# A change to a kernel

A Trainium2 kernel in Tile. Each change is traced through the code before it is run; then its result is given, and at the end why.

## The inputs

The reference program's inputs, by name, type and shape:

~~~text
x: float32 [64, 256, 256]
ctx_1024: float32 [64, 120, 256]
g_xattn: float32 [2]
g_ffn: float32 [2]
L0_xattn_Wq: float32 [1024, 256]
L0_xattn_Wk: float32 [1024, 256]
L0_xattn_Wv: float32 [1024, 256]
L0_xattn_Wo: float32 [256, 1024]
L0_xattn_bo: float32 [256]
L0_ffn_gate_w: float32 [256, 8]
L0_ffn_gate_b: float32 [8]
L0_ffn_expert_w: float32 [8, 256, 256]
L0_ffn_expert_b: float32 [8, 256]
L1_xattn_wq: float32 [256, 256]
L1_xattn_bq: float32 [256]
L1_xattn_wk: float32 [256, 256]
L1_xattn_bk: float32 [256]
L1_xattn_wv: float32 [256, 256]
L1_xattn_bv: float32 [256]
L1_xattn_wo: float32 [256, 256]
L1_xattn_bo: float32 [256]
L1_ffn_router_indices: int32 [512, 2]
L1_ffn_routing_weights: float32 [512, 8]
L1_ffn_gate_up_proj: float32 [8, 256, 512]
L1_ffn_gate_up_proj_bias: float32 [8, 512]
L1_ffn_down_proj: float32 [8, 256, 256]
L1_ffn_down_proj_bias: float32 [8, 256]
~~~

## The kernel

This version passes the check below.

~~~python
from contextlib import ExitStack
from itertools import product
import concourse.bass as bass
import concourse.tile as tile
from concourse import mybir
from concourse.masks import make_identity
from concourse._compat import with_exitstack
F32 = mybir.dt.float32
I32 = mybir.dt.int32
AF = mybir.ActivationFunctionType
ALU = mybir.AluOpType
AX = mybir.AxisListType
P = 128
D = 256
NQ = 256
NK = 120
NB = 2
NT = NB * NQ // P
TOK = NB * NQ
CTX = NB * NK
H0, D0 = 16, 64
H1, D1 = 16, 16
NC0 = H0 * D0 // P
NE = 8
VW = 2 * D1
EPS = 1e-5
THRESHOLD = 0.1
ALPHA = 1.702
LIMIT = 7.0
@with_exitstack
def kernel_body(
    ctx: ExitStack,
    tc: tile.TileContext,
    x,
    ctxT,
    g,
    wqT0,
    wkT0,
    wvT0,
    woT0,
    bo0,
    gate_w,
    gate_b,
    expert_w,
    expert_b,
    wq1,
    bq1,
    wk1,
    bk1,
    wv1,
    bv1,
    wo1,
    bo1,
    ridx,
    rw,
    gu_w,
    gu_b,
    dn_w,
    dn_b,
    out,
    n_groups,
):
    nc = tc.nc
    PSUM = bass.MemoryType.PSUM
    const = ctx.enter_context(tc.tile_pool(name="const", bufs=1))
    wp = ctx.enter_context(tc.tile_pool(name="weights", bufs=1))
    xp = ctx.enter_context(tc.tile_pool(name="x", bufs=3))
    cp = ctx.enter_context(tc.tile_pool(name="ctx", bufs=3))
    lnp = ctx.enter_context(tc.tile_pool(name="ln", bufs=2))
    xnp = ctx.enter_context(tc.tile_pool(name="xn", bufs=1))
    t4 = ctx.enter_context(tc.tile_pool(name="t4", bufs=4))
    qp = ctx.enter_context(tc.tile_pool(name="q", bufs=2))
    kp = ctx.enter_context(tc.tile_pool(name="k", bufs=2))
    vp = ctx.enter_context(tc.tile_pool(name="v", bufs=2))
    exp_f = ctx.enter_context(tc.tile_pool(name="exp_f", bufs=4))
    exp_b = ctx.enter_context(tc.tile_pool(name="exp_b", bufs=4))
    atp = ctx.enter_context(tc.tile_pool(name="attnT", bufs=8))
    aop = ctx.enter_context(tc.tile_pool(name="ao", bufs=1))
    bdp = ctx.enter_context(tc.tile_pool(name="bd", bufs=2))
    sm = ctx.enter_context(tc.tile_pool(name="small", bufs=4))
    ps_s = ctx.enter_context(tc.tile_pool(name="ps_s", bufs=2, space=PSUM))
    ps_m = ctx.enter_context(tc.tile_pool(name="ps_m", bufs=4, space=PSUM))
    def mm_psum():
        return ps_m.tile([P, 512], F32, tag="mm", name="mm")
    def t_psum():
        return ps_m.tile([P, 512], F32, tag="mm", name="tp")
    xv = x.rearrange("(b p c) d -> p b (c d)", p=P, c=NQ // P)
    ov = out.rearrange("(b p c) d -> p b (c d)", p=P, c=NQ // P)
    ctxv = ctxT.rearrange("(k p) n -> p k n", p=P)
    def load_group(gi):
        xt = xp.tile([P, NT, D], F32, tag="x", name="xt")
        nc.sync.dma_start(
            out=xt.rearrange("p (b c) d -> p b (c d)", b=NB),
            in_=xv[:, gi * NB : (gi + 1) * NB, :],
        )
        ct = cp.tile([P, 2, CTX], F32, tag="ct", name="ct")
        nc.sync.dma_start(out=ct, in_=ctxv[:, :, gi * CTX : (gi + 1) * CTX])
        return xt, ct
    first = load_group(0)
    def weight(ap, name, k):
        n = ap.shape[-1]
        t = wp.tile([P, k, n], F32, tag=name, name=name)
        nc.sync.dma_start(out=t, in_=ap.rearrange("(k p) n -> p k n", p=P))
        return t
    def rows(ap, name):
        n = ap.shape[-1]
        t = const.tile([P, n], F32, tag=name, name=name)
        nc.sync.dma_start(out=t, in_=ap.partition_broadcast(P))
        return t
    def plain(ap, name, dtype=F32):
        t = const.tile(list(ap.shape), dtype, tag=name, name=name)
        nc.sync.dma_start(out=t, in_=ap)
        return t
    ident = const.tile([P, P], F32, tag="ident", name="ident")
    make_identity(nc, ident)
    mhalf = const.tile([P, NT], F32, tag="mhalf", name="mhalf")
    nc.gpsimd.memset(mhalf, -0.5)
    wk0_s = weight(wkT0, "wk0", 2)
    wv0_s = weight(wvT0, "wv0", 2)
    wq0_s = weight(wqT0, "wq0", 2)
    g_s = rows(g, "g")
    bo0_s = rows(bo0, "bo0")
    wo0_s = weight(woT0, "wo0", NC0)
    gw_s = weight(gate_w, "gw", 2)
    gb_s = rows(gate_b, "gb")
    ew_s = wp.tile([P, 2, NE, D], F32, tag="ew", name="ew")
    for k in range(2):
        nc.sync.dma_start(
            out=ew_s[:, k], in_=expert_w[:, k * P : (k + 1) * P, :].rearrange("e p n -> p e n")
        )
    def padded(ap, name):
        t = const.tile([P, ap.shape[-1]], F32, tag=name, name=name)
        nc.gpsimd.memset(t, 0.0)
        nc.sync.dma_start(out=t[: ap.shape[0], :], in_=ap)
        return t
    eb_s = padded(expert_b, "eb")
    wT = const.tile([P, TOK], F32, tag="wT", name="wT")
    nc.gpsimd.memset(wT, 0.0)
    wq1_s = weight(wq1, "wq1", 2)
    wk1_s = weight(wk1, "wk1", 2)
    wv1_s = weight(wv1, "wv1", 2)
    wo1_s = weight(wo1, "wo1", 2)
    bq1_s = plain(bq1, "bq1")
    bk1_s = plain(bk1, "bk1")
    bv1_s = rows(bv1, "bv1")
    bo1_s = rows(bo1, "bo1")
    tg = const.tile([P, 4], F32, tag="tg", name="tg")
    nc.scalar.activation(tg, g_s, AF.Tanh)
    tg_x0, tg_x1, tg_f0, tg_f1 = (tg[:, i : i + 1] for i in range(4))
    nc.vector.tensor_scalar(bo0_s, bo0_s, tg_x0, None, ALU.mult)
    nc.vector.tensor_scalar(bo1_s, bo1_s, tg_x1, None, ALU.mult)
    hmask8 = const.tile([P, 8], F32, tag="hmask8", name="hmask8")
    nc.gpsimd.memset(hmask8, 1.0)
    nc.gpsimd.affine_select(
        out=hmask8, in_=hmask8, compare_op=ALU.is_ge, fill=0.0,
        base=0, pattern=[[-D1, 8]], channel_multiplier=1,
    )
    nc.gpsimd.affine_select(
        out=hmask8, in_=hmask8, compare_op=ALU.is_ge, fill=0.0,
        base=D1 - 1, pattern=[[D1, 8]], channel_multiplier=-1,
    )
    hmask = const.tile([P, 2], F32, tag="hmask", name="hmask")
    nc.gpsimd.tensor_tensor(hmask, hmask8[:, 0:2], hmask8[:, 2:4], ALU.add)
    nc.gpsimd.tensor_tensor(hmask, hmask, hmask8[:, 4:6], ALU.add)
    nc.gpsimd.tensor_tensor(hmask, hmask, hmask8[:, 6:8], ALU.add)
    vsp = []
    for i in range(2):
        t = const.tile([NK, NB, H1 // 2, 2 * VW], F32, tag=f"vsp{i}", name=f"vsp{i}")
        nc.gpsimd.memset(t, 0.0)
        vsp.append(t)
    def layernorm_T(xt):
        st = lnp.tile([P, NT, 6], F32, tag="st", name="st")
        mv = lnp.tile([P, NT, 2], F32, tag="mv", name="mv")
        for t in range(NT):
            nc.vector.bn_stats(out=st[:, t, :], in_=xt[:, t, :])
            nc.vector.bn_aggr(out=mv[:, t, :], in_=st[:, t, :])
        rstd = lnp.tile([P, NT], F32, tag="rstd", name="rstd")
        nc.gpsimd.tensor_scalar(rstd, mv[:, :, 1], EPS, None, ALU.add)
        nc.gpsimd.tensor_tensor(rstd, rstd, mhalf, ALU.pow)
        yield 0.5
        xn = xnp.tile([P, NT, D], F32, tag="xn", name="xn")
        for t in range(NT):
            nc.vector.tensor_scalar(
                xn[:, t, :], xt[:, t, :], mv[:, t, 0:1], rstd[:, t : t + 1],
                ALU.subtract, ALU.mult,
            )
        yield 0.5
        xnT = t4.tile([P, 2, TOK], F32, tag="t4", name="xnT")
        for k in range(2):
            tp = t_psum()
            for t in range(NT):
                nc.tensor.transpose(
                    tp[:, t * P : (t + 1) * P], xn[:, t, k * P : (k + 1) * P], ident
                )
            nc.scalar.copy(xnT[:, k, :], tp)
            yield 0.5
        return xnT
    def softmax(sp, scale, pool):
        sv = sp[:, :, : 4 * NK].rearrange("p j (c n) -> p j c n", n=NK)
        mx = sm.tile([P, 2, 4], F32, tag="mx", name="mx")
        nc.vector.tensor_reduce(mx, sv, AX.X, ALU.max)
        ex = pool.tile([P, 2, 4, NK], F32, tag="ex", name="ex")
        nc.vector.tensor_tensor(
            ex, sv, mx.unsqueeze(3).to_broadcast([P, 2, 4, NK]), ALU.subtract
        )
        nc.scalar.activation(ex, ex, AF.Exp, scale=scale)
        s = sm.tile([P, 2, 4], F32, tag="sum", name="sum")
        nc.vector.tensor_reduce(s, ex, AX.X, ALU.add)
        nc.vector.reciprocal(s, s)
        nc.gpsimd.tensor_tensor(
            ex, ex, s.unsqueeze(3).to_broadcast([P, 2, 4, NK]), ALU.mult
        )
        return ex
    def score_psum():
        return [ps_s.tile([P, 2, 512], F32, tag="sp", name="sp") for _ in range(2)]
    def transposed(blocks):
        tp = t_psum()
        for o, block in enumerate(blocks):
            nc.tensor.transpose(tp[:NK, o * P : (o + 1) * P], block, ident)
        aT = atp.tile([NK, 2, NQ], F32, tag="aT", name="aT")
        nc.scalar.copy(aT.rearrange("p j n -> p (j n)"), tp[:NK, :])
        return aT
    def project_out(xt, ts, aoT, w, n, gate):
        ps = mm_psum()
        for i in range(2):
            for c in range(n):
                nc.tensor.matmul(
                    ps[:, i * D : (i + 1) * D],
                    lhsT=aoT[:, c, i * P : (i + 1) * P],
                    rhs=w[:, c, :],
                    start=(c == 0),
                    stop=(c == n - 1),
                )
            if n > 2 and i == 0:
                yield 0.43 * n
        xs = xt[:, ts : ts + 2, :].rearrange("p t d -> p (t d)")
        nc.vector.scalar_tensor_tensor(xs, ps, gate, xs, ALU.mult, ALU.add)
        yield 0.43 * n
    def add_bias(xt, gated_bias):
        nc.gpsimd.tensor_tensor(
            xt, xt, gated_bias.unsqueeze(1).to_broadcast([P, NT, D]), ALU.add
        )
    def context0(ct):
        kT = kp.tile([P, NC0, CTX], F32, tag="kT", name="kT", bufs=1)
        for c2 in range(NC0 // 2):
            ps = mm_psum()
            for i in range(2):
                c = c2 * 2 + i
                for k in range(2):
                    nc.tensor.matmul(
                        ps[:, i * CTX : (i + 1) * CTX],
                        lhsT=wk0_s[:, k, c * P : (c + 1) * P],
                        rhs=ct[:, k, :],
                        start=(k == 0),
                        stop=(k == 1),
                    )
            nc.scalar.copy(
                kT[:, c2 * 2 : c2 * 2 + 2, :].rearrange("p c n -> p (c n)"), ps[:, : 2 * CTX]
            )
            yield 1.6
        vs = []
        for b in range(NB):
            v = vp.tile([NK, H0 * D0], F32, tag="v0", name="v0")
            for n in range(2):
                ps = mm_psum()
                for k in range(2):
                    nc.tensor.matmul(
                        ps[:NK, :],
                        lhsT=ct[:, k, b * NK : (b + 1) * NK],
                        rhs=wv0_s[:, k, n * 512 : (n + 1) * 512],
                        start=(k == 0),
                        stop=(k == 1),
                    )
                nc.scalar.copy(v[:, n * 512 : (n + 1) * 512], ps[:NK, :])
                yield 1.7
            vs.append(v)
        return kT, vs
    def attention0(xt, xnT, kT, vs):
        nch = NC0 // 2
        def queries(b, hf):
            qT = qp.tile([P, nch, NQ], F32, tag="qT", name="qT")
            for c2 in range(nch // 2):
                ps = mm_psum()
                for i in range(2):
                    c = hf * nch + c2 * 2 + i
                    for k in range(2):
                        nc.tensor.matmul(
                            ps[:, i * NQ : (i + 1) * NQ],
                            lhsT=wq0_s[:, k, c * P : (c + 1) * P],
                            rhs=xnT[:, k, b * NQ : (b + 1) * NQ],
                            start=(k == 0),
                            stop=(k == 1),
                        )
                nc.scalar.copy(
                    qT[:, c2 * 2 : c2 * 2 + 2, :].rearrange("p c n -> p (c n)"), ps
                )
                yield 1.7
            return qT
        def scores(b, hf, qT):
            sps = score_psum()
            for u in (1, 0):
                for i in range(2):
                    ci = u * 2 + i
                    for t, j in product(range(2), range(2)):
                        o = (t * 2 + i) * NK
                        r = slice(j * D0, (j + 1) * D0)
                        nc.tensor.matmul(
                            sps[u][:, j, o : o + NK],
                            lhsT=qT[r, ci, t * P : (t + 1) * P],
                            rhs=kT[r, hf * nch + ci, b * NK : (b + 1) * NK],
                            start=True,
                            stop=True,
                        )
            exs = {u: softmax(sps[u], D0**-0.5, exp_f) for u in (1, 0)}
            yield 1.8
            return exs
        def attend(b, hf, exs, aoT):
            aTs = {}
            for c in reversed(range(nch)):
                ex = exs[c // 2]
                aTs[c] = transposed(
                    [ex[:, j, t * 2 + c % 2, :] for j in range(2) for t in range(2)]
                )
                yield 0.45
            pss = [mm_psum() for _ in range(nch // 2)]
            for c in range(nch):
                for j in range(2):
                    h = 2 * (hf * nch + c) + j
                    nc.tensor.matmul(
                        pss[c // 2][j * D0 : (j + 1) * D0, c % 2 * NQ : (c % 2 + 1) * NQ],
                        lhsT=vs[b][:, h * D0 : (h + 1) * D0],
                        rhs=aTs[c][:, j, :],
                        start=True,
                        stop=True,
                    )
            for c2 in range(nch // 2):
                c = hf * nch + c2 * 2
                nc.scalar.copy(
                    aoT[:, c : c + 2, :], pss[c2].rearrange("p (i n) -> p i n", i=2)
                )
            yield 2.2
        def finish(b, hf, exs):
            yield from attend(b, hf, exs, aoT[b])
            if hf == 1:
                yield from project_out(xt, b * 2, aoT[b], wo0_s, NC0, tg_x0)
        add_bias(xt, bo0_s)
        aoT = {}
        before = None
        for b in range(NB):
            aoT[b] = aop.tile([P, NC0, NQ], F32, tag="ao0", name="ao0")
            for hf in range(2):
                qT = yield from queries(b, hf)
                exs = yield from scores(b, hf, qT)
                if before is not None:
                    yield from finish(*before)
                before = (b, hf, exs)
        yield from finish(*before)
    def add_weighted_bias(xt, w, bias):
        tp = t_psum()
        for t in range(NT):
            nc.tensor.transpose(tp[:NE, t * P : (t + 1) * P], w[:, t, :], ident)
        nc.scalar.copy(wT[:NE, :], tp[:NE, :])
        yield 0.5
        for tt in range(NT // 2):
            ps = mm_psum()
            for i in range(2):
                t = tt * 2 + i
                nc.tensor.matmul(
                    ps[:, i * D : (i + 1) * D],
                    lhsT=wT[:, t * P : (t + 1) * P],
                    rhs=bias,
                    start=True,
                    stop=True,
                )
            xs = xt[:, tt * 2 : tt * 2 + 2, :].rearrange("p t d -> p (t d)")
            nc.vector.tensor_tensor(xs, ps, xs, ALU.add)
            yield 0.9
    def ffn0(xt):
        xnT = yield from layernorm_T(xt)
        ps = mm_psum()
        for t in range(NT):
            for k in range(2):
                nc.tensor.matmul(
                    ps[:, t * NE : (t + 1) * NE],
                    lhsT=xnT[:, k, t * P : (t + 1) * P],
                    rhs=gw_s[:, k, :],
                    start=(k == 0),
                    stop=(k == 1),
                )
        full = [P, NT, NE]
        w = sm.tile(full, F32, tag="w", name="w")
        s = sm.tile([P, NT], F32, tag="ws", name="ws")
        z = sm.tile([P, NT], F32, tag="wz", name="wz")
        wide = s.unsqueeze(2).to_broadcast(full)
        nc.vector.tensor_tensor(
            w, ps[:, : NT * NE].rearrange("p (t e) -> p t e", t=NT),
            gb_s.unsqueeze(1).to_broadcast(full), ALU.add,
        )
        nc.vector.tensor_reduce(s, w, AX.X, ALU.max)
        nc.vector.tensor_tensor(w, w, wide, ALU.subtract)
        nc.scalar.activation(w, w, AF.Exp)
        yield 1.8
        nc.vector.tensor_reduce(s, w, AX.X, ALU.add)
        nc.vector.reciprocal(s, s)
        nc.vector.tensor_tensor(w, w, wide, ALU.mult)
        nc.vector.scalar_tensor_tensor(w, w, THRESHOLD, w, ALU.is_ge, ALU.mult)
        nc.vector.tensor_reduce(s, w, AX.X, ALU.add)
        nc.vector.tensor_scalar(z, s, 0.0, None, ALU.is_equal)
        nc.vector.tensor_tensor(s, s, z, ALU.add)
        nc.vector.reciprocal(s, s)
        nc.vector.tensor_tensor(w, w, wide, ALU.mult)
        nc.vector.tensor_scalar(w, w, tg_f0, None, ALU.mult)
        yield 1.0
        for t in range(NT):
            for e2 in range(NE // 2):
                ps = mm_psum()
                for k in range(2):
                    nc.tensor.matmul(
                        ps,
                        lhsT=xnT[:, k, t * P : (t + 1) * P],
                        rhs=ew_s[:, k, e2 * 2 : e2 * 2 + 2, :].rearrange("p e n -> p (e n)"),
                        start=(k == 0),
                        stop=(k == 1),
                    )
                for i in range(2):
                    e = e2 * 2 + i
                    nc.vector.scalar_tensor_tensor(
                        xt[:, t, :], ps[:, i * D : (i + 1) * D], w[:, t, e : e + 1],
                        xt[:, t, :], ALU.mult, ALU.add,
                    )
                yield 1.7
            if t == 0:
                yield from add_weighted_bias(xt, w, eb_s)
    def context1(ct, v):
        ps = mm_psum()
        for m in range(2):
            for k in range(2):
                nc.tensor.matmul(
                    ps[:, m * CTX : (m + 1) * CTX],
                    lhsT=wk1_s[:, k, m * P : (m + 1) * P],
                    rhs=ct[:, k, :],
                    start=(k == 0),
                    stop=(k == 1),
                )
        kT = kp.tile([P, 2, CTX], F32, tag="kT1", name="kT1", bufs=1)
        for m in range(2):
            nc.scalar.activation(
                kT[:, m, :], ps[:, m * CTX : (m + 1) * CTX], AF.Identity,
                bias=bk1_s[:, m : m + 1],
            )
        yield 1.6
        ps = mm_psum()
        for b in range(NB):
            for k in range(2):
                nc.tensor.matmul(
                    ps[:NK, b * D : (b + 1) * D],
                    lhsT=ct[:, k, b * NK : (b + 1) * NK],
                    rhs=wv1_s[:, k, :],
                    start=(k == 0),
                    stop=(k == 1),
                )
        pv = ps[:NK, :].rearrange("p (b r i d) -> p b r i d", b=NB, i=2, d=D1)
        bv = bv1_s[:NK, :].rearrange("p (r i d) -> p r i d", i=2, d=D1)
        for i in range(2):
            for b in range(NB):
                o = i * (VW + D1)
                nc.vector.tensor_tensor(
                    v[:, b, :, o : o + D1], pv[:, b, :, i, :], bv[:, :, i, :], ALU.add
                )
        yield 1.7
        return kT
    def attention1(xt, kT, v):
        xnT = yield from layernorm_T(xt)
        qT = t4.tile([P, 2, TOK], F32, tag="t4", name="qT1")
        for m in range(2):
            ps = mm_psum()
            for k in range(2):
                nc.tensor.matmul(
                    ps,
                    lhsT=wq1_s[:, k, m * P : (m + 1) * P],
                    rhs=xnT[:, k, :],
                    start=(k == 0),
                    stop=(k == 1),
                )
            nc.scalar.activation(qT[:, m, :], ps, AF.Identity, bias=bq1_s[:, m : m + 1])
            yield 1.7
        aoT = t4.tile([P, 2, TOK], F32, tag="t4", name="ao1")
        add_bias(xt, bo1_s)
        def scores(b, m):
            kbd = bdp.tile([P, 2, NK], F32, tag="kbd", name="kbd")
            nc.gpsimd.tensor_tensor(
                kbd,
                kT[:, m, b * NK : (b + 1) * NK].unsqueeze(1).to_broadcast([P, 2, NK]),
                hmask.unsqueeze(2).to_broadcast([P, 2, NK]),
                ALU.mult,
            )
            sps = score_psum()
            for t in range(2):
                o = b * NQ + t * P
                for r in range(4):
                    rows = slice(r * VW, (r + 1) * VW)
                    nc.tensor.matmul(
                        sps[r // 2][:, r % 2, t * 2 * NK : (t + 1) * 2 * NK],
                        lhsT=qT[rows, m, o : o + P],
                        rhs=kbd[rows].rearrange("p h n -> p (h n)"),
                        start=True,
                        stop=True,
                    )
            exs = [softmax(sp, D1**-0.5, exp_b) for sp in sps]
            yield 1.0
            return exs
        def attend(b, m, exs):
            aTs = []
            for r in range(4):
                ex = exs[r // 2]
                aTs.append(
                    transposed([ex[:, r % 2, t * 2 + i, :] for i in range(2) for t in range(2)])
                )
                yield 0.45
            ps = mm_psum()
            for i in range(2):
                for r in reversed(range(4)):
                    nc.tensor.matmul(
                        ps[r * VW : (r + 1) * VW, :NQ],
                        lhsT=v[:, b, m * 4 + r, i * VW : (i + 1) * VW],
                        rhs=aTs[r][:, i, :],
                        start=(i == 0),
                        stop=(i == 1),
                    )
            nc.scalar.copy(aoT[:, m, b * NQ : (b + 1) * NQ], ps[:, :NQ])
            yield 1.2
        def finish(b, m, exs):
            yield from attend(b, m, exs)
            if m == 1:
                yield from project_out(
                    xt, b * 2, aoT[:, :, b * NQ : (b + 1) * NQ], wo1_s, 2, tg_x1
                )
        before = None
        for b in range(NB):
            for m in range(2):
                exs = yield from scores(b, m)
                if before is not None:
                    yield from finish(*before)
                before = (b, m, exs)
        yield from finish(*before)
    def ffn1(xt):
        shape = [P, NT, NE]
        idx = sm.tile([P, NT, 2], I32, tag="idx", name="idx", bufs=1)
        rws = sm.tile(shape, F32, tag="rws", name="rws", bufs=1)
        for b in range(NB):
            tb = slice(b * NQ, (b + 1) * NQ)
            nc.sync.dma_start(
                out=idx[:, b * 2 : b * 2 + 2, :], in_=ridx[tb, :].rearrange("(p c) k -> p c k", p=P)
            )
            nc.sync.dma_start(
                out=rws[:, b * 2 : b * 2 + 2, :], in_=rw[tb, :].rearrange("(p c) e -> p c e", p=P)
            )
        gub_s = plain(gu_b, "gub")
        dnb_s = padded(dn_b, "dnb")
        lane_i = sm.tile([P, NE], I32, tag="lane_i", name="lane_i", bufs=1)
        nc.gpsimd.iota(lane_i, pattern=[[1, NE]], base=0, channel_multiplier=0)
        lane = sm.tile([P, NE], F32, tag="lane", name="lane", bufs=1)
        nc.vector.tensor_copy(lane, lane_i)
        idxf = sm.tile([P, NT, 2], F32, tag="idxf", name="idxf", bufs=1)
        nc.vector.tensor_copy(idxf, idx)
        w = sm.tile(shape, F32, tag="w1", name="w1", bufs=1)
        hit = sm.tile(shape, F32, tag="hit", name="hit", bufs=1)
        for k, o in enumerate((w, hit)):
            nc.vector.tensor_tensor(
                o, lane.unsqueeze(1).to_broadcast(shape),
                idxf[:, :, k : k + 1].to_broadcast(shape), ALU.is_equal,
            )
        nc.vector.tensor_tensor(w, w, hit, ALU.add)
        nc.vector.tensor_tensor(w, w, rws, ALU.mult)
        nc.vector.tensor_scalar(w, w, tg_f1, None, ALU.mult)
        xnT = yield from layernorm_T(xt)
        yield from add_weighted_bias(xt, w, dnb_s)
        for e in range(NE):
            gu = exp_b.tile([P, 2, 2, D], F32, tag="ex", name="gu")
            nc.sync.dma_start(out=gu, in_=gu_w[e].rearrange("(k p) s n -> p k s n", p=P))
            dn = cp.tile([P, 2, D], F32, tag="ct", name="dn")
            nc.sync.dma_start(out=dn, in_=dn_w[e].rearrange("(k p) n -> p k n", p=P))
            hT = t4.tile([P, 2, TOK], F32, tag="t4", name="hT")
            for m in range(2):
                pss = []
                for s in range(2):
                    ps = mm_psum()
                    for k in range(2):
                        nc.tensor.matmul(
                            ps,
                            lhsT=gu[:, k, s, m * P : (m + 1) * P],
                            rhs=xnT[:, k, :],
                            start=(k == 0),
                            stop=(k == 1),
                        )
                    pss.append(ps)
                gate = atp.tile([P, TOK], F32, tag="aT", name="gate")
                up = atp.tile([P, TOK], F32, tag="aT", name="up")
                sig = atp.tile([P, TOK], F32, tag="aT", name="sig")
                nc.vector.tensor_scalar(
                    gate, pss[0], gub_s[:, e, 0, m : m + 1], LIMIT, ALU.add, ALU.min
                )
                nc.vector.tensor_scalar(
                    up, pss[1], gub_s[:, e, 1, m : m + 1], LIMIT, ALU.add, ALU.min
                )
                nc.vector.tensor_scalar(up, up, -LIMIT, 1.0, ALU.max, ALU.add)
                nc.scalar.activation(sig, gate, AF.Sigmoid, scale=ALPHA)
                nc.vector.tensor_tensor(gate, gate, sig, ALU.mult)
                nc.vector.tensor_tensor(hT[:, m, :], up, gate, ALU.mult)
                yield 3.4
            for tt in range(NT // 2):
                ps = mm_psum()
                for i in range(2):
                    t = tt * 2 + i
                    for m in range(2):
                        nc.tensor.matmul(
                            ps[:, i * D : (i + 1) * D],
                            lhsT=hT[:, m, t * P : (t + 1) * P],
                            rhs=dn[:, m, :],
                            start=(m == 0),
                            stop=(m == 1),
                        )
                for i in range(2):
                    t = tt * 2 + i
                    nc.vector.scalar_tensor_tensor(
                        xt[:, t, :], ps[:, i * D : (i + 1) * D], w[:, t, e : e + 1],
                        xt[:, t, :], ALU.mult, ALU.add,
                    )
                yield 1.7
    def front(xt, ct):
        xnT = yield from layernorm_T(xt)
        kT, vs = yield from context0(ct)
        yield from attention0(xt, xnT, kT, vs)
    def back(gi, xt, ct):
        kT = yield from context1(ct, vsp[gi % 2])
        yield from ffn0(xt)
        yield from attention1(xt, kT, vsp[gi % 2])
        if gi == 0:
            yield from ffn1(xt)
        nc.sync.dma_start(
            out=ov[:, gi * NB : (gi + 1) * NB, :],
            in_=xt.rearrange("p (b c) d -> p b (c d)", b=NB),
        )
    def together(*stages):
        live = [[0.0, i, g, total] for i, (g, total) in enumerate(stages)]
        while live:
            s = min(live)
            try:
                s[0] += next(s[2]) / s[3]
            except StopIteration:
                live.remove(s)
    FRONT, BACK, FIRST = 66.0, 63.0, 105.0
    loaded = {0: first}
    for gi in range(n_groups + 1):
        stages = []
        if gi + 1 < n_groups:
            loaded[gi + 1] = load_group(gi + 1)
        if gi > 0:
            stages.append((back(gi - 1, *loaded.pop(gi - 1)), FIRST if gi == 1 else BACK))
        if gi < n_groups:
            stages.append((front(*loaded[gi]), FRONT))
        together(*stages)
def _laid_out(i):
    import numpy as np
    c = np.ascontiguousarray
    a = {k: np.asarray(v) for k, v in i.items()}
    def columns(v):
        return c(v.reshape(-1, P).T)
    gu = a["L1_ffn_gate_up_proj"]
    gub = a["L1_ffn_gate_up_proj_bias"]
    return {
        "x": c(a["x"].reshape(-1, D)),
        "ctxT": c(a["ctx_1024"].reshape(-1, D).T),
        "g": np.concatenate([a["g_xattn"], a["g_ffn"]]),
        "wqT0": c(a["L0_xattn_Wq"].T),
        "wkT0": c(a["L0_xattn_Wk"].T),
        "wvT0": c(a["L0_xattn_Wv"].T),
        "woT0": c(a["L0_xattn_Wo"].T),
        "bo0": c(a["L0_xattn_bo"]),
        "gate_w": c(a["L0_ffn_gate_w"]),
        "gate_b": c(a["L0_ffn_gate_b"]),
        "expert_w": c(a["L0_ffn_expert_w"]),
        "expert_b": c(a["L0_ffn_expert_b"]),
        "wq1": c(a["L1_xattn_wq"]),
        "bq1": columns(a["L1_xattn_bq"]),
        "wk1": c(a["L1_xattn_wk"]),
        "bk1": columns(a["L1_xattn_bk"]),
        "wv1": c(a["L1_xattn_wv"]),
        "bv1": c(a["L1_xattn_bv"]),
        "wo1": c(a["L1_xattn_wo"]),
        "bo1": c(a["L1_xattn_bo"]),
        "ridx": c(a["L1_ffn_router_indices"]),
        "rw": c(a["L1_ffn_routing_weights"]),
        "gu_w": c(gu.reshape(NE, D, D, 2).transpose(0, 1, 3, 2)),
        "gu_b": c(gub.reshape(NE, 2, P, 2).transpose(2, 0, 3, 1)),
        "dn_w": c(a["L1_ffn_down_proj"]),
        "dn_b": c(a["L1_ffn_down_proj_bias"]),
    }
def _program(arrays, n_tokens, n_groups):
    import concourse.bacc as bacc
    nc = bacc.Bacc("TRN2", target_bir_lowering=False, num_devices=1)
    args = [
        nc.dram_tensor(f"in_{k}", v.shape, mybir.dt.from_np(v.dtype), kind="ExternalInput").ap()
        for k, v in arrays.items()
    ]
    args.append(nc.dram_tensor("out_x", (n_tokens, D), F32, kind="ExternalOutput").ap())
    with tile.TileContext(nc) as tc:
        kernel_body(tc, *args, n_groups=n_groups)
    return nc
def kernel(**inputs):
    from concourse.bass_utils import run_bass_kernel_spmd
    arrays = _laid_out(inputs)
    n = arrays["x"].shape[0]
    nc = _program(arrays, n, n // TOK)
    r = run_bass_kernel_spmd(nc, [{f"in_{k}": v for k, v in arrays.items()}], core_ids=[0])
    return r.results[0]["out_x"].reshape(n // NQ, NQ, D)
~~~

## The check

Each version is built for the chip and then run in the instruction-level simulator with its race detector on. The run must end, and the outputs must be finite and agree with the reference within bounds. A version can fail by a data race, a semaphore race, a deadlock, NaN or inf, wrong values, a read of memory that it has not written, or a refusal by the build. The simulator fills memory that was never written with NaN and refuses most reads of bytes that still belong to an earlier tile. Tile gives a tile its slot at its first write; tiles of one tag take their slots in the order in which the code first writes them, while other ready work may be reordered; a deadlock over slots is found when the kernel is built. The race detector takes semaphore waits and drains, with what follows from them, as order. Queue order serves between TensorE's matmuls and transposes, except in the row-tile case below; on another engine it does not order a compute instruction's write after an earlier compute instruction's read, whatever the distance. It also counts as data races, when nothing orders them, two engines on one PSUM bank and 32-partition quadrant, reads included; two matmuls from different row tiles of one tiling mode into one bank and quadrant; and two Pool instructions in which different Q7 cores both read or both write the same 16 partitions, the cores being counted from each operand's start partition. A wait on an engine's compute instruction covers its earlier compute instructions. Most reads of SBUF or PSUM bytes last written under another tensor's name are refused, padding included.

## Change 1, to the kernel above

~~~diff
--- before.py
+++ after.py
@@ -23,6 +23,7 @@
 NC0 = H0 * D0 // P
 NE = 8
 VW = 2 * D1
+EW = 32
 EPS = 1e-5
 THRESHOLD = 0.1
 ALPHA = 1.702
@@ -64,16 +65,16 @@
     PSUM = bass.MemoryType.PSUM
     const = ctx.enter_context(tc.tile_pool(name="const", bufs=1))
     wp = ctx.enter_context(tc.tile_pool(name="weights", bufs=1))
-    xp = ctx.enter_context(tc.tile_pool(name="x", bufs=3))
-    cp = ctx.enter_context(tc.tile_pool(name="ctx", bufs=3))
+    xp = ctx.enter_context(tc.tile_pool(name="x", bufs=4))
+    cp = ctx.enter_context(tc.tile_pool(name="ctx", bufs=4))
     lnp = ctx.enter_context(tc.tile_pool(name="ln", bufs=2))
-    xnp = ctx.enter_context(tc.tile_pool(name="xn", bufs=1))
-    t4 = ctx.enter_context(tc.tile_pool(name="t4", bufs=4))
-    qp = ctx.enter_context(tc.tile_pool(name="q", bufs=2))
+    xnp = ctx.enter_context(tc.tile_pool(name="xn", bufs=3))
+    t4 = ctx.enter_context(tc.tile_pool(name="t4", bufs=5))
+    qp = ctx.enter_context(tc.tile_pool(name="q", bufs=3))
     kp = ctx.enter_context(tc.tile_pool(name="k", bufs=2))
     vp = ctx.enter_context(tc.tile_pool(name="v", bufs=2))
     exp_f = ctx.enter_context(tc.tile_pool(name="exp_f", bufs=4))
-    exp_b = ctx.enter_context(tc.tile_pool(name="exp_b", bufs=4))
+    exp_b = ctx.enter_context(tc.tile_pool(name="exp_b", bufs=3))
     atp = ctx.enter_context(tc.tile_pool(name="attnT", bufs=8))
     aop = ctx.enter_context(tc.tile_pool(name="ao", bufs=1))
     bdp = ctx.enter_context(tc.tile_pool(name="bd", bufs=2))
@@ -96,7 +97,9 @@
         ct = cp.tile([P, 2, CTX], F32, tag="ct", name="ct")
         nc.sync.dma_start(out=ct, in_=ctxv[:, :, gi * CTX : (gi + 1) * CTX])
         return xt, ct
-    first = load_group(0)
+    order = list(range(1, n_groups))
+    order.insert(max(len(order) - 2, 0), 0)
+    first = load_group(order[0])
     def weight(ap, name, k):
         n = ap.shape[-1]
         t = wp.tile([P, k, n], F32, tag=name, name=name)
@@ -121,21 +124,27 @@
     g_s = rows(g, "g")
     bo0_s = rows(bo0, "bo0")
     wo0_s = weight(woT0, "wo0", NC0)
-    gw_s = weight(gate_w, "gw", 2)
-    gb_s = rows(gate_b, "gb")
+    gw_s = wp.tile([P, 2, EW], F32, tag="gw", name="gw")
+    nc.gpsimd.memset(gw_s, 0.0)
+    nc.sync.dma_start(out=gw_s[:, :, :NE], in_=gate_w.rearrange("(k p) n -> p k n", p=P))
+    gb_s = const.tile([P, 1], F32, tag="gb", name="gb")
+    nc.gpsimd.memset(gb_s, 0.0)
+    for t in range(NT):
+        nc.sync.dma_start(out=gb_s[t * EW : t * EW + NE, :], in_=gate_b)
     ew_s = wp.tile([P, 2, NE, D], F32, tag="ew", name="ew")
     for k in range(2):
         nc.sync.dma_start(
             out=ew_s[:, k], in_=expert_w[:, k * P : (k + 1) * P, :].rearrange("e p n -> p e n")
         )
-    def padded(ap, name):
-        t = const.tile([P, ap.shape[-1]], F32, tag=name, name=name)
+    def strips(ap, name):
+        t = const.tile([P, 2, D], F32, tag=name, name=name)
         nc.gpsimd.memset(t, 0.0)
-        nc.sync.dma_start(out=t[: ap.shape[0], :], in_=ap)
-        return t
-    eb_s = padded(expert_b, "eb")
-    wT = const.tile([P, TOK], F32, tag="wT", name="wT")
-    nc.gpsimd.memset(wT, 0.0)
+        for i in range(NT):
+            nc.sync.dma_start(out=t[i * EW : i * EW + NE, i % 2, :], in_=ap)
+        return t.rearrange("p i d -> p (i d)")
+    eb_s = strips(expert_b, "eb")
+    w_s = const.tile([P, NT, EW], F32, tag="w_s", name="w_s")
+    nc.gpsimd.memset(w_s, 0.0)
     wq1_s = weight(wq1, "wq1", 2)
     wk1_s = weight(wk1, "wk1", 2)
     wv1_s = weight(wv1, "wv1", 2)
@@ -278,7 +287,7 @@
     def attention0(xt, xnT, kT, vs):
         nch = NC0 // 2
         def queries(b, hf):
-            qT = qp.tile([P, nch, NQ], F32, tag="qT", name="qT")
+            qTs = []
             for c2 in range(nch // 2):
                 ps = mm_psum()
                 for i in range(2):
@@ -291,12 +300,12 @@
                             start=(k == 0),
                             stop=(k == 1),
                         )
-                nc.scalar.copy(
-                    qT[:, c2 * 2 : c2 * 2 + 2, :].rearrange("p c n -> p (c n)"), ps
-                )
+                qT = qp.tile([P, 2, NQ], F32, tag="qT", name="qT")
+                nc.scalar.copy(qT.rearrange("p c n -> p (c n)"), ps)
+                qTs.append(qT)
                 yield 1.7
-            return qT
-        def scores(b, hf, qT):
+            return qTs
+        def scores(b, hf, qTs):
             sps = score_psum()
             for u in (1, 0):
                 for i in range(2):
@@ -306,7 +315,7 @@
                         r = slice(j * D0, (j + 1) * D0)
                         nc.tensor.matmul(
                             sps[u][:, j, o : o + NK],
-                            lhsT=qT[r, ci, t * P : (t + 1) * P],
+                            lhsT=qTs[u][r, i, t * P : (t + 1) * P],
                             rhs=kT[r, hf * nch + ci, b * NK : (b + 1) * NK],
                             start=True,
                             stop=True,
@@ -349,55 +358,51 @@
         for b in range(NB):
             aoT[b] = aop.tile([P, NC0, NQ], F32, tag="ao0", name="ao0")
             for hf in range(2):
-                qT = yield from queries(b, hf)
-                exs = yield from scores(b, hf, qT)
+                qTs = yield from queries(b, hf)
+                exs = yield from scores(b, hf, qTs)
                 if before is not None:
                     yield from finish(*before)
                 before = (b, hf, exs)
         yield from finish(*before)
     def add_weighted_bias(xt, w, bias):
         tp = t_psum()
-        for t in range(NT):
-            nc.tensor.transpose(tp[:NE, t * P : (t + 1) * P], w[:, t, :], ident)
-        nc.scalar.copy(wT[:NE, :], tp[:NE, :])
-        yield 0.5
-        for tt in range(NT // 2):
-            ps = mm_psum()
-            for i in range(2):
-                t = tt * 2 + i
-                nc.tensor.matmul(
-                    ps[:, i * D : (i + 1) * D],
-                    lhsT=wT[:, t * P : (t + 1) * P],
-                    rhs=bias,
-                    start=True,
-                    stop=True,
-                )
-            xs = xt[:, tt * 2 : tt * 2 + 2, :].rearrange("p t d -> p (t d)")
-            nc.vector.tensor_tensor(xs, ps, xs, ALU.add)
-            yield 0.9
+        nc.tensor.transpose(tp[:, :P], w.rearrange("p t e -> p (t e)"), ident)
+        wT = lnp.tile([P, P], F32, tag="wT", name="wT")
+        nc.scalar.copy(wT, tp[:, :P])
+        yield 0.2
+        pss = [mm_psum() for _ in range(2)]
+        for h in range(2):
+            r = slice(h * 2 * EW, (h + 1) * 2 * EW)
+            nc.tensor.matmul(pss[h], lhsT=wT[r, :], rhs=bias[r, :], start=True, stop=True)
+        for h in range(2):
+            xs = xt[:, h * 2 : h * 2 + 2, :].rearrange("p t d -> p (t d)")
+            nc.vector.tensor_tensor(xs, pss[h], xs, ALU.add)
+        yield 1.2
     def ffn0(xt):
         xnT = yield from layernorm_T(xt)
         ps = mm_psum()
-        for t in range(NT):
-            for k in range(2):
+        for k in range(2):
+            for t in range(NT):
                 nc.tensor.matmul(
-                    ps[:, t * NE : (t + 1) * NE],
-                    lhsT=xnT[:, k, t * P : (t + 1) * P],
-                    rhs=gw_s[:, k, :],
+                    ps[t * EW : (t + 1) * EW, :P],
+                    lhsT=gw_s[:, k, :],
+                    rhs=xnT[:, k, t * P : (t + 1) * P],
                     start=(k == 0),
                     stop=(k == 1),
                 )
+        lg = lnp.tile([P, P], F32, tag="lg", name="lg")
+        nc.scalar.activation(lg, ps[:, :P], AF.Identity, bias=gb_s)
+        yield 0.6
+        tp = t_psum()
+        nc.tensor.transpose(tp[:, :P], lg, ident)
+        logits = tp[:, :P].rearrange("p (t e) -> p t e", t=NT)[:, :, :NE]
         full = [P, NT, NE]
-        w = sm.tile(full, F32, tag="w", name="w")
+        w = w_s[:, :, :NE]
         s = sm.tile([P, NT], F32, tag="ws", name="ws")
         z = sm.tile([P, NT], F32, tag="wz", name="wz")
         wide = s.unsqueeze(2).to_broadcast(full)
-        nc.vector.tensor_tensor(
-            w, ps[:, : NT * NE].rearrange("p (t e) -> p t e", t=NT),
-            gb_s.unsqueeze(1).to_broadcast(full), ALU.add,
-        )
-        nc.vector.tensor_reduce(s, w, AX.X, ALU.max)
-        nc.vector.tensor_tensor(w, w, wide, ALU.subtract)
+        nc.vector.tensor_reduce(s, logits, AX.X, ALU.max)
+        nc.vector.tensor_tensor(w, logits, wide, ALU.subtract)
         nc.scalar.activation(w, w, AF.Exp)
         yield 1.8
         nc.vector.tensor_reduce(s, w, AX.X, ALU.add)
@@ -430,7 +435,7 @@
                     )
                 yield 1.7
             if t == 0:
-                yield from add_weighted_bias(xt, w, eb_s)
+                yield from add_weighted_bias(xt, w_s, eb_s)
     def context1(ct, v):
         ps = mm_psum()
         for m in range(2):
@@ -535,14 +540,11 @@
                 yield from project_out(
                     xt, b * 2, aoT[:, :, b * NQ : (b + 1) * NQ], wo1_s, 2, tg_x1
                 )
-        before = None
         for b in range(NB):
             for m in range(2):
                 exs = yield from scores(b, m)
-                if before is not None:
-                    yield from finish(*before)
-                before = (b, m, exs)
-        yield from finish(*before)
+                yield 2.0
+                yield from finish(b, m, exs)
     def ffn1(xt):
         shape = [P, NT, NE]
         idx = sm.tile([P, NT, 2], I32, tag="idx", name="idx", bufs=1)
@@ -556,14 +558,16 @@
                 out=rws[:, b * 2 : b * 2 + 2, :], in_=rw[tb, :].rearrange("(p c) e -> p c e", p=P)
             )
         gub_s = plain(gu_b, "gub")
-        dnb_s = padded(dn_b, "dnb")
+        dnb_s = strips(dn_b, "dnb")
         lane_i = sm.tile([P, NE], I32, tag="lane_i", name="lane_i", bufs=1)
         nc.gpsimd.iota(lane_i, pattern=[[1, NE]], base=0, channel_multiplier=0)
         lane = sm.tile([P, NE], F32, tag="lane", name="lane", bufs=1)
         nc.vector.tensor_copy(lane, lane_i)
         idxf = sm.tile([P, NT, 2], F32, tag="idxf", name="idxf", bufs=1)
         nc.vector.tensor_copy(idxf, idx)
-        w = sm.tile(shape, F32, tag="w1", name="w1", bufs=1)
+        w_r = sm.tile([P, NT, EW], F32, tag="w1", name="w1", bufs=1)
+        nc.gpsimd.memset(w_r, 0.0)
+        w = w_r[:, :, :NE]
         hit = sm.tile(shape, F32, tag="hit", name="hit", bufs=1)
         for k, o in enumerate((w, hit)):
             nc.vector.tensor_tensor(
@@ -574,13 +578,20 @@
         nc.vector.tensor_tensor(w, w, rws, ALU.mult)
         nc.vector.tensor_scalar(w, w, tg_f1, None, ALU.mult)
         xnT = yield from layernorm_T(xt)
-        yield from add_weighted_bias(xt, w, dnb_s)
+        yield from add_weighted_bias(xt, w_r, dnb_s)
+        dns = [
+            aop.tile([P, 4, 2, D], F32, tag="ao0", name="dn"),
+            kp.tile([P, 4, 2, D], F32, tag="kT", name="dn", bufs=1),
+        ]
         for e in range(NE):
-            gu = exp_b.tile([P, 2, 2, D], F32, tag="ex", name="gu")
+            nc.sync.dma_start(
+                out=dns[e // 4][:, e % 4], in_=dn_w[e].rearrange("(k p) n -> p k n", p=P)
+            )
+        for e in range(NE):
+            gu = vp.tile([P, 2, 2, D], F32, tag="v0", name="gu")
             nc.sync.dma_start(out=gu, in_=gu_w[e].rearrange("(k p) s n -> p k s n", p=P))
-            dn = cp.tile([P, 2, D], F32, tag="ct", name="dn")
-            nc.sync.dma_start(out=dn, in_=dn_w[e].rearrange("(k p) n -> p k n", p=P))
-            hT = t4.tile([P, 2, TOK], F32, tag="t4", name="hT")
+            dn = dns[e // 4][:, e % 4]
+            hTs = [qp.tile([P, TOK], F32, tag="qT", name="hT") for _ in range(2)]
             for m in range(2):
                 pss = []
                 for s in range(2):
@@ -594,8 +605,8 @@
                             stop=(k == 1),
                         )
                     pss.append(ps)
-                gate = atp.tile([P, TOK], F32, tag="aT", name="gate")
-                up = atp.tile([P, TOK], F32, tag="aT", name="up")
+                gate = exp_f.tile([P, TOK], F32, tag="ex", name="gate")
+                up = exp_f.tile([P, TOK], F32, tag="ex", name="up")
                 sig = atp.tile([P, TOK], F32, tag="aT", name="sig")
                 nc.vector.tensor_scalar(
                     gate, pss[0], gub_s[:, e, 0, m : m + 1], LIMIT, ALU.add, ALU.min
@@ -603,10 +614,12 @@
                 nc.vector.tensor_scalar(
                     up, pss[1], gub_s[:, e, 1, m : m + 1], LIMIT, ALU.add, ALU.min
                 )
-                nc.vector.tensor_scalar(up, up, -LIMIT, 1.0, ALU.max, ALU.add)
-                nc.scalar.activation(sig, gate, AF.Sigmoid, scale=ALPHA)
-                nc.vector.tensor_tensor(gate, gate, sig, ALU.mult)
-                nc.vector.tensor_tensor(hT[:, m, :], up, gate, ALU.mult)
+                nc.scalar.activation(sig, gate, AF.Exp, scale=-ALPHA)
+                nc.gpsimd.tensor_scalar(up, up, -LIMIT, 1.0, ALU.max, ALU.add)
+                nc.gpsimd.tensor_tensor(up, up, gate, ALU.mult)
+                nc.vector.tensor_scalar(sig, sig, 1.0, None, ALU.add)
+                nc.vector.reciprocal(sig, sig)
+                nc.vector.tensor_tensor(hTs[m], up, sig, ALU.mult)
                 yield 3.4
             for tt in range(NT // 2):
                 ps = mm_psum()
@@ -615,7 +628,7 @@
                     for m in range(2):
                         nc.tensor.matmul(
                             ps[:, i * D : (i + 1) * D],
-                            lhsT=hT[:, m, t * P : (t + 1) * P],
+                            lhsT=hTs[m][:, t * P : (t + 1) * P],
                             rhs=dn[:, m, :],
                             start=(m == 0),
                             stop=(m == 1),
@@ -627,38 +640,55 @@
                         xt[:, t, :], ALU.mult, ALU.add,
                     )
                 yield 1.7
-    def front(xt, ct):
-        xnT = yield from layernorm_T(xt)
-        kT, vs = yield from context0(ct)
+    def front(turn, xt, ct):
+        if turn == 0:
+            xnT = yield from layernorm_T(xt)
+            kT, vs = yield from context0(ct)
+        else:
+            kT, vs = yield from context0(ct)
+            xnT = yield from layernorm_T(xt)
         yield from attention0(xt, xnT, kT, vs)
-    def back(gi, xt, ct):
-        kT = yield from context1(ct, vsp[gi % 2])
-        yield from ffn0(xt)
-        yield from attention1(xt, kT, vsp[gi % 2])
-        if gi == 0:
-            yield from ffn1(xt)
+    def back(turn, gi, xt, ct):
+        kT = yield from context1(ct, vsp[turn % 2])
+        yield from attention1(xt, kT, vsp[turn % 2])
+        if gi != 0:
+            store(gi, xt)
+    def routed(gi, xt):
+        yield from ffn1(xt)
+        store(gi, xt)
+    def store(gi, xt):
         nc.sync.dma_start(
             out=ov[:, gi * NB : (gi + 1) * NB, :],
             in_=xt.rearrange("p (b c) d -> p b (c d)", b=NB),
         )
     def together(*stages):
-        live = [[0.0, i, g, total] for i, (g, total) in enumerate(stages)]
+        live = [[0.0, i, *stage] for i, stage in enumerate(stages)]
         while live:
             s = min(live)
             try:
                 s[0] += next(s[2]) / s[3]
+                if s[4] and s[0] >= 1.0:
+                    live.remove(s)
             except StopIteration:
                 live.remove(s)
-    FRONT, BACK, FIRST = 66.0, 63.0, 105.0
-    loaded = {0: first}
-    for gi in range(n_groups + 1):
+    FRONT, MIDDLE, BACK = 66.0, 33.0, 35.0
+    ROUTED = (28.0, 56.0)
+    loaded = [first]
+    for turn in range(n_groups + 2):
         stages = []
-        if gi + 1 < n_groups:
-            loaded[gi + 1] = load_group(gi + 1)
-        if gi > 0:
-            stages.append((back(gi - 1, *loaded.pop(gi - 1)), FIRST if gi == 1 else BACK))
-        if gi < n_groups:
-            stages.append((front(*loaded[gi]), FRONT))
+        if turn + 1 < n_groups:
+            loaded.append(load_group(order[turn + 1]))
+        if turn > 1:
+            stages.append((back(turn, order[turn - 2], *loaded[turn - 2]), BACK, False))
+        if 0 < turn <= n_groups:
+            stages.append((ffn0(loaded[turn - 1][0]), MIDDLE, False))
+        if turn < n_groups:
+            stages.append((front(turn, *loaded[turn]), FRONT, False))
+        if turn == n_groups:
+            rest = routed(0, loaded[order.index(0)][0])
+        if turn >= n_groups:
+            last = turn > n_groups
+            stages.append((rest, ROUTED[last], not last))
         together(*stages)
 def _laid_out(i):
     import numpy as np
~~~

### Trace

**1. The diff, hunk by hunk.**
- Pools: x 4, ctx 4, xn 3, t4 5, q 3, exp_b 3.
- `order` puts group 0 at index n_groups-3.
- `gw_s` is padded to 32 columns per k, `gb_s` becomes a [128,1] column, and `strips` replaces `padded`. `w_s` is a const [128,4,32]; the const `wT` goes.
- `queries` yields two 2 KiB `qT` tiles.
- `add_weighted_bias`: one transpose, then two K=64 matmuls into two banks.
- `ffn0`: gate logits are built transposed in four column strips, biased by ScalarE and transposed back.
- `attention1` loses its pipelining.
- `ffn1`: `dn` moves to tags ao0/kT, `gu` to v0, `hT` to qT, `gate`/`up` to exp_f; the sigmoid is rebuilt from Exp.
- The driver runs three stages per turn, and `routed` spans the last two turns.

**2. SBUF space, in bytes per partition** (32-byte padding).
- const 16768: ident 512, bo0/bv1/bo1 3072, eb and dnb 4096, w_s 512, vsp 8192, gub 128, eight small ones 256.
- weights 57600: four at 8192, ew 16384, four at 2048, gw 256.
- x 16384, ct 4·1920 = 7680, ln 2·1184 = 2368, xn 12288, t4 20480, q 6144.
- k 8192+1920 = 10112, v 8192, exp_f 15360, exp_b 11520, attnT 16384, ao 8192, bd 1920, small 1408.

The total is 212800. The Trainium skill's SBUF page gives 224 KiB less 16 KiB of scratch, 212992. Against that figure it fits by 192 bytes. Small reserves of the builder are not visible, so a thin risk remains.

**3. Gate matmuls.** `ps[t * EW : (t + 1) * EW, :P]` with `lhsT=gw_s[:, k, :]` has K=128, M=32 and output starts 0/32/64/96. Does the k-outer order break accumulation? k=0 starts four groups in one bank, t=0..3, then k=1 adds. The skill's PSUM page says a first matmul clears the bank only on the quadrants it writes. Each strip is its own quadrant, so no group clears another. All four use the same full row range, so no two row tiles meet.

**4. Logits.** `activation(lg, ps[:, :P], ... bias=gb_s)` reads all 128 partitions; every one was written, because `gw_s` was memset to 0 before its DMA. Row t*32+e gets bias e from `gb_s[t * EW : t * EW + NE, :]`. After the transpose, token p has column t*32+e, and `[:, :, :NE]` picks the eight. `tensor_tensor(w, logits, wide, ...)` has one PSUM input, which VectorE allows. The softmax matches the earlier one.

**5. The `gb_s` DMA.** Its destination is [8,1] and `in_=gate_b` is the one-dimensional [8] that `rows` used to broadcast. Both have eight elements. Whether the builder insists on equal rank is not decided by the printed lines. This is a possible refusal, not an established one.

**6. Weighted bias.** `w_s` is memset to 0 and only `[:, :, :NE]` is rewritten, so the full [128,128] transpose reads written bytes. Half h=0 uses rows 0–63: t=0 has its bias in columns 0–255 and t=1 in 256–511 through `t[i * EW : i * EW + NE, i % 2, :]`. The product is [128,512] with each token block in its own half; h=1 does the same for t=2,3. The two matmuls are different row tiles, but `pss = [mm_psum() for _ in range(2)]` gives them separate banks, which closes the collision question. `w_r` is memset before `w` is written.

**7. Live tiles in code order.** A middle turn runs back, ffn0 and front.
- t4: front xnT, ffn0 xnT, then at most two of back's xnT, qT1 and ao1 are four of five. In turn n_groups, routed's xnT replaces front's: four again.
- xt: positions turn-2 to turn+1 are four of four. Group 0, index n-3, stays until turn n+1, but the last load (position n-1) comes at turn n-2, when n-4, n-3 and n-2 hold the other three.
- qT: two live of three; the scores read `qTs[u][r, i, ...]`, which is ci = u*2+i. hT: two.
- exp_b: one `scores` makes two and `finish` consumes them before the next pair, so three suffice. exp_f: two pending plus two new fill four; `gate`/`up` come only after the last front.
- attnT: four plus four of eight; later four plus one `sig`.

**8. Layer norms with `bufs=2`.** At turn n, ffn0 takes `mv` at progress 0 and routed takes one next. Back is at 1.6/35 = 0.046, while ffn0 resumes at 0.015 and finishes `xn`. Two are live at most. In middle turns front reaches its norm near 13.2/66 = 0.2 and back at 0.094, well apart.

**9. PSUM slots.** `project_out` holds one mm bank over a yield; the others need at most three within a segment (`tp` plus two), and four exist. Score tiles are consumed before their yield. No circular wait appears.

**10. Borrowed tags.** `dns` takes ao0 (8192) and kT (7680 raised to 8192) at turn n, after the last front. The eight DMAs write each [2,256] slice before `dn[:, m, :]` is read. `gu` takes v0 after the last `vs` reads. Each consumer reads under its own tile.

**11. Group 0's order.** Front is at turn n-3, ffn0 at n-2, back at n-1 and `routed` from turn n. `if gi != 0` withholds the early store and `routed` stores once. For n_groups of 1 or 2 this order breaks: with 1, `routed` runs before `back`. With x of [64, 256, 256] and TOK of 512, n_groups is 32, so those cases do not arise here. `rest` resumes at turn n+1 until it ends.

**12. Expert arithmetic.** sig = 1 + exp(-1.702·gate), inverted, times (up+1)·gate equals the earlier product. Overflow needs gate below about -52, unlikely with normalised inputs and ordinary weights. Pool touches only SBUF, with every operand starting at partition 0, so core shares coincide. VectorE waits for Pool's `up` through tile tracking.

**13. Weighing.** No certain fault was found. The riskiest new access is the pair of K=64 bias matmuls from different row tiles, closed by the two separate `mm_psum()` banks. What remains is a build refusal, from the rank of the `gate_b` DMA or the thin SBUF margin. The forecast is a pass.

Verdict before the run: it passes the check (chance of passing: 75 in 100).

### Result

The version passed the check. It also gave the right result on a Trainium2 chip.

## Why change 1 passed

A near version deadlocked:

~~~text
DeadlockException: Deadlock detected!
Tile dn_30867 (needed by I-30868, InstDMACopy from kernel.py::589) is waiting for a slot of tag 'ct' of pool 'ctx' (bufs=4); all of that tag's slots are held by ct_27363, ct_28329, dn_30391, dn_30632.
Tile gu_31073 (needed by I-31074, InstDMACopy from kernel.py::587) is waiting for a slot of tag 'ex' of pool 'exp_f' (bufs=4); all of that tag's slots are held by gu_30389, gu_30630, gu_30865, gu_30986.
Tile xn_30321 (needed by I-30322, InstTensorScalarPtr from kernel.py::192) is waiting for a slot of tag 'xn' (without tag= or offset=, a tile's tag is its name) of pool 'xn' (bufs=1); all of that tag's slots are held by xn_30316.
[cut]
~~~

From that version to this one (the hunks that bear on the fault; 9 others are left out):

~~~diff
--- before.py
+++ after.py
@@ -69,11 +69,11 @@
     cp = ctx.enter_context(tc.tile_pool(name="ctx", bufs=4))
     lnp = ctx.enter_context(tc.tile_pool(name="ln", bufs=2))
-    xnp = ctx.enter_context(tc.tile_pool(name="xn", bufs=1))
+    xnp = ctx.enter_context(tc.tile_pool(name="xn", bufs=3))
     t4 = ctx.enter_context(tc.tile_pool(name="t4", bufs=5))
-    qp = ctx.enter_context(tc.tile_pool(name="q", bufs=2))
+    qp = ctx.enter_context(tc.tile_pool(name="q", bufs=3))
     kp = ctx.enter_context(tc.tile_pool(name="k", bufs=2))
     vp = ctx.enter_context(tc.tile_pool(name="v", bufs=2))
     exp_f = ctx.enter_context(tc.tile_pool(name="exp_f", bufs=4))
-    exp_b = ctx.enter_context(tc.tile_pool(name="exp_b", bufs=4))
+    exp_b = ctx.enter_context(tc.tile_pool(name="exp_b", bufs=3))
     atp = ctx.enter_context(tc.tile_pool(name="attnT", bufs=8))
     aop = ctx.enter_context(tc.tile_pool(name="ao", bufs=1))
@@ -583,10 +580,17 @@
         xnT = yield from layernorm_T(xt)
         yield from add_weighted_bias(xt, w_r, dnb_s)
+        dns = [
+            aop.tile([P, 4, 2, D], F32, tag="ao0", name="dn"),
+            kp.tile([P, 4, 2, D], F32, tag="kT", name="dn", bufs=1),
+        ]
         for e in range(NE):
-            gu = exp_f.tile([P, 2, 2, D], F32, tag="ex", name="gu")
+            nc.sync.dma_start(
+                out=dns[e // 4][:, e % 4], in_=dn_w[e].rearrange("(k p) n -> p k n", p=P)
+            )
+        for e in range(NE):
+            gu = vp.tile([P, 2, 2, D], F32, tag="v0", name="gu")
             nc.sync.dma_start(out=gu, in_=gu_w[e].rearrange("(k p) s n -> p k s n", p=P))
-            dn = cp.tile([P, 2, D], F32, tag="ct", name="dn")
-            nc.sync.dma_start(out=dn, in_=dn_w[e].rearrange("(k p) n -> p k n", p=P))
-            hT = qp.tile([P, 2, TOK], F32, tag="qT", name="hT")
+            dn = dns[e // 4][:, e % 4]
+            hTs = [qp.tile([P, TOK], F32, tag="qT", name="hT") for _ in range(2)]
             for m in range(2):
                 pss = []
~~~

The riskiest place is turn n_groups, where `ffn0` and `routed` run `layernorm_T` together. By `together` with MIDDLE 33 and ROUTED 28, the code order is: `ffn0` writes `xn` (at 0.015), `routed` writes `xn` (0.018), `ffn0` k=0 transposes (0.030), `routed` k=0 (0.036), `ffn0` k=1 (0.045).

With one `xn` slot, `routed`'s `xn` waits for `ffn0`'s k=1 transposes. Their `tp` has tag "mm", whose tiles are first written in code order, so it comes after `routed`'s k=0 `tp`, which needs `routed`'s `xn`. That is a cycle. `xnp` with `bufs=3` breaks it.

The message names the pair: `xn_30321` waits on `xn_30316`, bufs=1; the ids leave room for four `tensor_scalar` writes between. The waits of `dn_30867` on 'ct' and `gu_31073` on 'ex' are likely downstream: expert 0 needs `routed`'s `xnT`. The message is cut, and changing `xn` alone was not run. The passing version also takes `dn` off 'ct', where two live ctx tiles left only two slots, into ao0 and kT, and moves `gu` to v0.

The kernel before had `bufs=1` too, safe because `front`'s norm ended at 2.0/66, before `back`'s began after 3.3/63 (3.3/105 in the first turn with a `back`). The deciding rule is slot order by tag, from the stated check; the message shows the wait.

The trace in hindsight. The forecast was right, but the deciding point was missed: steps 7 and 8 counted t4, `mv` and other slots and never asked what three `xn` slots prevent. Step 8 did place `ffn0` and `routed` together at turn n.

Step 9 overcounts in "at most three within a segment (`tp` plus two)": the most is two, since `add_weighted_bias` copies `tp` out and yields before `pss` is taken. Its "No circular wait appears" held, without testing the interleaved transposes.

The pass settles the rank of the `gate_b` DMA in step 5 and the thin margin in step 2; the sum 212800 recounts. Step 5 rested on unseen builder behaviour.

To carry over. When a change lets two generators run the same helper at once, list their tile first writes in interleaved order and check that a single-slot tile in one does not wait on a later shared-tag tile that the other must write first.
